# A change to a kernel

A Trainium2 kernel in raw Bass. Each change is traced through the code before it is run; then its result is given, and at the end why.

## The inputs

From the reference program:

~~~python
kernel_name = 'mk_adj_preln_d4_adj_r2_19f644'
~~~

The reference program's inputs, by name, type and shape:

~~~text
x: float32 [8, 1024, 128]
adj: int32 [8, 1024, 1024]
L0_gnn_W: float32 [256, 128]
L0_gnn_b: float32 [128]
L1_gnn_W: float32 [128, 128]
L1_gnn_a: float32 [256, 1]
L2_gnn_W: float32 [128, 128]
L2_gnn_a: float32 [32]
L2_gnn_bias: float32 [128]
L3_gnn_a_0: float32 [128, 1]
L3_gnn_a_1: float32 [128, 1]
L3_gnn_a_2: float32 [128, 1]
L3_gnn_a_3: float32 [128, 1]
~~~

## The kernel

This version passes the check below. Parts that the changes do not touch are left out, as marked.

~~~python
from contextlib import ExitStack
import concourse.bass as bass
from concourse import mybir
ALU = mybir.AluOpType
ACT = mybir.ActivationFunctionType
AX = mybir.AxisListType
F32 = mybir.dt.float32
BF16 = mybir.dt.bfloat16
I32 = mybir.dt.int32
U16 = mybir.dt.uint16
P = 128
EPS = 1e-5
FIRST = 25
HEADS = 8
KINDS = 4
NEG = -float(2 ** 66)
LOWEST = -3.0e38
SLOPE1, SLOPE2, SLOPE3 = 0.4, 0.2, 0.2
PAD = 16
def graph_layers(nc, x, adj, W0, b0, W1, a1, W2, a2, bias2, a3, out):
    B, N, D = x.shape
    T = N // P
    HALF = N // 2
# ... lines 24 to 30 stand in the diff
    GROUPS = ROWS // QUAD
    GROUPS2 = HEADS * T // QUAD
    SLOTS = 2 * HEADS
    A_H0, A_H1, A_PARTS1, A_MASK1, A_H2, A_PARTS2 = 0, 1, 2, 3, 3 + T // 2, 4 + T // 2
    A_S2, A_MASK2 = A_PARTS2 + 1, A_PARTS2 + 2
    A_BACK = A_MASK2 + HEADS * T // 2
    A_H3, A_L3 = A_BACK + 1, A_BACK + 2
# ... lines 38 to 40 left out
    B_MASK2 = B_U2 + HEADS // 2
    B_BACK = B_MASK2 + HEADS * T // 2
# ... lines 43 to 46 left out
    C_L2 = C_U2 + HEADS // 2
# ... lines 48 to 51 left out
    hrows = nc.dram_tensor("hrows", [B * STRIDE, D], F32, kind="Internal").ap()
    x_view = x.rearrange("b (t p) f -> b p t f", p=P)
# ... lines 54 to 58 left out
    with ExitStack() as ctx:
        def sb(name, shape, dt):
            return ctx.enter_context(nc.sbuf_tensor(name, shape, dt))
        def psum(name, shape, dt):
            return ctx.enter_context(nc.psum_tensor(name, shape, dt))
        def sem(name):
            return ctx.enter_context(nc.semaphore(name))
        identity = sb("identity", [P, P], F32)
        identity16 = sb("identity16", [P, P], BF16)
        ones = sb("ones", [P, P], F32)
        ones16 = sb("ones16", [P, 1], BF16)
        zeros = sb("zeros", [PAD, D], F32)
        countdown = sb("countdown", [P, N], U16)
        row_base = sb("row_base", [P, B], F32)
        w0_own = sb("w0_own", [D, D], F32)
        w0_agg = sb("w0_agg", [D, D], F32)
        b0_row = sb("b0_row", [1, D], F32)
        w1 = sb("w1", [D, D], F32)
        w2 = sb("w2", [D, D], F32)
        bias2_cols = sb("bias2_cols", [P, 2], F32)
        a3_cols = sb("a3_cols", [D, KINDS], F32)
        w1_a = sb("w1_a", [D, 2], F32)
        w2_a = sb("w2_a", [D, 2 * HEADS], F32)
        pick = sb("pick", [96, HEADS, P], BF16)
        xg = sb("xg", [P, T, D], F32)
        h = sb("h", [P, T, D], F32)
        hT = sb("hT", [D, N], F32)
        s = sb("s", [P, T, D], F32)
        adj_nat = sb("adj_nat", [P, 2, T, N], BF16)
        adj_turned = sb("adj_turned", [P, T, N], BF16)
        agg = sb("agg", [P, T, D], F32)
        U = sb("U", [P, HEADS, N], F32)
        W = sb("W", [P, SLOTS, N], F32)
        V = sb("V", [P, T, HEADS], F32)
# ... lines 93 to 98 left out
        adj_in = sb("adj_in", [P, 2, N], I32)
        key = sb("key", [P, N], F32)
        top = sb("top", [P, 8 * ROUNDS], F32)
        index = sb("index", [P, 2, FIRST], I32)
        near = sb("near", [P, FIRST, D], F32)
        near_max = sb("near_max", [P, D], F32)
        mask_rows = sb("mask_rows", [P, 2, N], BF16)
        mask_row = mask_rows[:, 0, :]
        su = sb("su", [P, T, HEADS], F32)
        rest = sb("rest", [P, T, HEADS], F32)
        parts = sb("parts", [P, T, 96], BF16)
        part_rows = sb("part_rows", [96, N], BF16)
        peak = sb("peak", [P, 8], F32)
        minus_max = sb("minus_max", [P, 8], F32)
        total = sb("total", [P, 8], F32)
        inv_total = sb("inv_total", [P, 8], F32)
        a1_all = agg[:, 0:2, :].rearrange("p a f -> p (a f)")
        a2_all = agg[:, 2, 0:2 * HID]
        s_now = sb("s_now", [P, D], F32)
        peak3 = sb("peak3", [P, 2], F32)
        minus_max3 = sb("minus_max3", [P, 2], F32)
        total3 = sb("total3", [P, 2], F32)
# ... lines 121 to 126 stand in the diff
        aggT = W[:, 7, :]
        gelu_out = W[:, 0, :]
        sums_turned = [W[:, 8 + q, :] for q in range(2)]
        probsT = [W[:, 4 + q, :].rearrange("p (t i) -> p t i", t=T) for q in range(2)]
        psA = psum("psA", [P, N], F32)
        psB = psum("psB", [P, N], F32)
# ... lines 133 to 145 stand in the diff
        weights_made = sem("weights_made")
        first_var = sem("first_var")
        first_std = sem("first_std")
        first_scale = sem("first_scale")
        first_h = sem("first_h")
        var_ready = sem("var_ready")
        std_ready = sem("std_ready")
        scale_ready = sem("scale_ready")
        h_ready = sem("h_ready")
        hT_ready = sem("hT_ready")
        adj_nat_ready = sem("adj_nat_ready")
        adj_turned_ready = sem("adj_turned_ready")
# ... lines 158 to 163 stand in the diff
        B_full, B_free = sem("B_full"), sem("B_free")
        C_full, C_free = sem("C_full"), sem("C_free")
        O_full, O_free = sem("O_full"), sem("O_free")
        parts_ready = sem("parts_ready")
        part_rows_ready = sem("part_rows_ready")
        u_ready = sem("u_ready")
        masks_ready = sem("masks_ready")
# ... lines 171 to 188 left out
        passed = sem("passed")
        block = ctx.enter_context(nc.Block())
        @block.sync
        def _(sp):
            a1_row = a1.rearrange("n c -> (c n)")
            loads = [
                (w0_own[:], W0[0:D, :]), (w0_agg[:], W0[D:2 * D, :]),
                (b0_row[:], b0.rearrange("(c n) -> c n", c=1)),
                (w1[:], W1), (a1_all, a1_row.partition_broadcast(P)),
                (w2[:], W2), (a2_all, a2.partition_broadcast(P)),
            ]
# ... lines 200 to 227 stand in the diff
                sp.dma_start(h[:], hrows[bass.ds(b * STRIDE, N), :].rearrange("(t p) f -> p t f", p=P))\
                    .then_inc(h_loaded, 16)
            def graph(b, prep):
                if prep:
                    load_adj_tile(b + 1, 0)
                    load_adj_tile(b + 1, 1)
                sp.wait_ge(out_stored, b * 16 + 1)
                sp.sem_inc(passed, 1)
                load_x(b)
                if prep:
                    for t in range(2, T):
                        load_adj_tile(b + 1, t)
                    sp.wait_ge(O_full, b * O_USES + O_USES)
                    sp.sem_inc(passed, 1)
                    load_h(b + 1)
            load_h(0)
            sp.sem_inc(out_stored, 1)
            with sp.Fori(0, B - 1) as b:
                graph(b, True)
            graph(B - 1, False)
            sp.wait_ge(out_stored, B * 16 + 1)
        @block.gpsimd
        def _(pool):
            nc.gpsimd.memset(identity[:], 0.0).then_inc(zeroed, 1)
            nc.gpsimd.memset(identity16[:], 0.0).then_inc(zeroed, 1)
            nc.gpsimd.memset(zeros[:], 0.0).then_inc(zeroed, 1)
            nc.gpsimd.memset(ones[:], 1.0).then_inc(consts_made, 1)
            nc.gpsimd.memset(ones16[:], 1.0).then_inc(consts_made, 1)
            pool.wait_ge(zeroed, 3)
            for m in (identity, identity16):
                nc.gpsimd.affine_select(out=m[:], in_=m[:], compare_op=ALU.not_equal, fill=1.0, base=0,
                                        pattern=[[-1, P]], channel_multiplier=1).then_inc(consts_made, 1)
            nc.gpsimd.memset(bias2_cols[:], 0.0).then_inc(cleared, 1)
            nc.gpsimd.memset(parts[:], 0.0).then_inc(cleared, 1)
            nc.gpsimd.memset(pick[:], 0.0).then_inc(zeroed, 1)
            pool.wait_ge(zeroed, 4)
            for part in range(3):
                pool.wait_ge(consts_made, 4 + part)
                rows = pick[32 * part:32 * part + HEADS, :, :]
                nc.gpsimd.affine_select(out=rows, in_=rows, compare_op=ALU.not_equal, fill=1.0, base=0,
                                        pattern=[[-1, HEADS], [0, P]], channel_multiplier=1).then_inc(consts_made, 1)
            pool.wait_ge(consts_made, 7)
            nc.gpsimd.iota(countdown[:], pattern=[[-1, N]], base=N, channel_multiplier=0,
# ... lines 271 to 291 stand in the diff
            eng.wait_ge(adj_in_loaded[0], (b * (T // 2) + (i + (T - 1)) // 2) * 16)
            eng.wait_ge(adj_in_loaded[1], (b * (T // 2) + (i + (T - 2)) // 2) * 16)
        @block.vector
        def _(dve):
            def norm_stats(xv, ready, made, count, scaled):
                for t in range(T):
                    nc.vector.bn_stats(stats[:, t, :], xv[:, t, :])
                dve.drain()
                for t in range(T):
                    nc.vector.bn_aggr(mean_var[:, t, :], stats[:, t, :])
                dve.drain()
                nc.vector.tensor_scalar(var_eps[:], mean_var[:, :, 1], EPS, None, ALU.add).then_inc(ready, 1)
                dve.wait_ge(made, count)
                nc.vector.reciprocal(rstd[:], std[:])
# ... lines 306 to 333 stand in the diff
                nc.vector.scalar_tensor_tensor(out=key[:], in0=row, scalar=0.0, in1=countdown[:],
                                               op0=ALU.not_equal, op1=ALU.mult).then_inc(adj_keyed, 1)
            def list_round(r):
                dve.drain()
                nc.vector.max(out=top[:, 8 * r:8 * r + 8], in_=key[:])
                if r < ROUNDS - 1:
                    dve.drain()
                    nc.vector.match_replace(out=key[:], in_to_replace=top[:, 8 * r:8 * r + 8],
                                            in_values=key[:], imm_value=0.0)
            def list_index(b, dst):
                dve.drain()
                nc.vector.tensor_scalar(dst.rearrange("p a n -> p (a n)"), top[:, 0:FIRST], -1.0, row_base[:, bass.ds(b, 1)],
                                        ALU.mult, ALU.add).then_inc(index_ready, 1)
            def neighbour_list(b, t, q):
                wait_tile(dve, b, t, q)
                list_keys(adj_in[:, q:q + 1, :])
# ... lines 350 to 361 stand in the diff
                if c == 1:
                    dve.drain()
                    nc.vector.tensor_tensor(row, row, near_max[:], ALU.max).then_inc(agg_ready, 1)
# ... lines 365 to 374 stand in the diff
                dve.wait_ge(O_full, b * O_USES + o_use + 1)
                uv = acc[:, 0:2 * T * heads].rearrange("p (t c h) -> p t c h", t=T, c=2)
                u, v = uv[:, :, 0, :], uv[:, :, 1, :]
                nc.vector.tensor_scalar(V[:, :, 0:heads], v, 1.0 - slope, None, ALU.mult).then_inc(v_ready, 1)
                nc.vector.tensor_scalar(su[:, :, 0:heads], u, slope, None, ALU.mult)
                if layer == 2:
                    nc.vector.tensor_copy(many_kinds[:], acc[0:1, HALF:HALF + 1]).then_inc(many_kinds_ready, 1)
                dve.drain()
                dve.sem_inc(O_free, 1)
                src = su
                for part in range(3):
                    dst = parts[:, :, 32 * part:32 * part + heads]
                    last = nc.vector.tensor_copy(dst, src[:, :, 0:heads])
                    if part < 2:
                        dve.drain()
                        nc.vector.tensor_tensor(rest[:, :, 0:heads], src[:, :, 0:heads], dst, ALU.subtract)
                        dve.drain()
                        src = rest
                last.then_inc(parts_ready, 1)
            def score_row(b, n, slot, a_first, b_first):
# ... lines 395 to 398 left out
                dve.sem_inc(passed, 1)
                col = slot % 8
                nc.vector.tensor_tensor_reduce(out=W[:, slot, :], in0=W[:, slot, :], in1=ps[:], scale=1.0,
                                               scalar=LOWEST, op0=ALU.add, op1=ALU.max,
                                               accum_out=peak[:, col:col + 1]).then_inc(free, 1)
            def shifts(lo):
                nc.vector.tensor_scalar(minus_max[:, lo:lo + 4], peak[:, lo:lo + 4], -1.0, None,
# ... lines 406 to 412 stand in the diff
                dve.wait_ge(x_loaded, b * 16 + 16)
                dve.wait_ge(O_full, b * O_USES + O_L0 + 1)
                nc.vector.scalar_tensor_tensor(out=flat(xg[:]), in0=acc[:], scalar=0.0, in1=flat(xg[:]),
                                               op0=ALU.max, op1=ALU.add).then_inc(x_updated, 1)
                dve.wait_ge(x_updated, b * 4 + 1)
                dve.sem_inc(O_free, 1)
                normalise(b, 1)
                if prep:
                    wait_tile(dve, b + 1, 1, 1)
                    list_keys(adj_in[:, 1:2, :])
                    for r in range(ROUNDS - 1):
                        list_round(r)
                dve.drain()
                dve.wait_ge(C_full, b * C_USES + C_VALUES + 1)
                nc.vector.tensor_tensor(near_max[:], psC[:, 0:P], identity[:], ALU.mult)
                dve.drain()
                nc.vector.reduce_sum(squares[:], near_max[:], AX.X)
                dve.drain()
                nc.vector.tensor_tensor(beyond[:], squares[:], psC[:, P:P + 1], ALU.not_equal).then_inc(beyond_ready, 1)
                dve.drain()
                dve.sem_inc(C_free, 1)
                if prep:
                    list_round(ROUNDS - 1)
                    list_index(b + 1, index[:, 1:2, :])
                split_left(b, 1, SLOPE1, 1, O_V1)
                if prep:
                    max_part(b + 1, 0, 0)
                for g in range(2):
                    for jt in range(4 * g, 4 * g + 4):
# ... lines 442 to 446 left out
                        nc.vector.tensor_scalar(mask_rows[:, jt % 2, :], adj_turned[:, jt, :], 0.0, NEG,
                                                ALU.is_le, ALU.mult).then_inc(masks_ready, 1)
                        if jt >= 4 * g + 1:
                            score_row(b, jt, jt - 1, A_MASK1 + (jt - 1) // 2 + 1, B_MASK1 + (jt - 1) // 2 + 1)
                    if prep and g == 0:
                        max_part(b + 1, 0, 1)
                    jt = 4 * g + 3
                    score_row(b, jt + 1, jt, A_MASK1 + jt // 2 + 1, B_MASK1 + jt // 2 + 1)
                    dve.drain()
                    shifts(4 * g)
                def scale_s1(g):
                    dve.wait_ge(row_probs, b * ROWS + 4 * g + 4)
                    nc.vector.reciprocal(inv_total[:, 4 * g:4 * g + 4], total[:, 4 * g:4 * g + 4])
                    dve.drain()
                    for jt in range(4 * g, 4 * g + 4):
                        last = nc.vector.tensor_scalar(s[:, jt, :], s[:, jt, :], inv_total[:, jt:jt + 1], None,
                                                       ALU.mult)
# ... lines 464 to 466 left out
                for jt in range(T):
                    nc.vector.tensor_scalar(adj_turned[:, jt, :], adj_turned[:, jt, :], 0.0, NEG,
                                            ALU.is_equal, ALU.mult).then_inc(masks_ready, 1)
                scale_s1(1)
                if prep:
                    neighbour_list(b + 1, 2, 0)
                    neighbour_max(b + 1, 1)
# ... lines 474 to 477 left out
                if prep:
                    neighbour_list(b + 1, 3, 1)
                split_left(b, 2, SLOPE2, HEADS, O_V2)
                if prep:
                    neighbour_max(b + 1, 2)
                    neighbour_list(b + 1, 4, 0)
                dve.wait_ge(s_ready, b * 2 + 2)
                def scale_s(jt, lo):
                    dve.wait_ge(row_probs, b * ROWS + jt * HEADS + (T + lo + QUAD))
                    nc.vector.reciprocal(inv_total[:, lo:lo + 4], total[:, lo:lo + 4])
                    dve.drain()
                    dve.wait_ge(row_used, b * ROWS + jt * HEADS + (T + 8 + lo - QUAD))
                    cols = slice(lo * HID, (lo + 4) * HID)
                    nc.vector.tensor_tensor(
                        s_now[:, cols].rearrange("p (h e) -> p h e", h=4),
                        s[:, bass.ds(jt, 1), cols].rearrange("p a (h e) -> p (a h) e", h=4),
                        inv_total[:, lo:lo + 4].unsqueeze(2).to_broadcast([P, 4, HID]), ALU.mult).then_inc(s_scaled, 1)
                def next_list(i, step):
                    if not prep:
                        return
                    if step < 2:
                        max_part(b + 1, i + (T - 5), step)
                    elif step == 2:
                        wait_late_tile(dve, b + 1, i)
                        list_keys(adj_in[:, bass.ds((i + 1) % 2, 1), :])
                    elif step < 3 + ROUNDS:
                        list_round(step - 3)
                        if step == 2 + ROUNDS:
                            list_index(b + 1, index[:, bass.ds((i + 1) % 2, 1), :])
                def score_group(i, k, in_between):
                    jt, lo = i * 2 + k // 2, k % 2 * QUAD
                    for hd in range(lo, lo + QUAD):
                        score_row(b, jt * HEADS + (T + hd + 1), k % 4 * QUAD + hd % QUAD,
# ... lines 511 to 514 left out
                    dve.drain()
# ... lines 516 to 519 left out
                dve.sem_inc(passed, 1)
# ... lines 521 to 529 left out
                for q, (ps, full, count, free) in enumerate(((psA, A_full, b * A_USES + A_BACK + 1, A_free),
# ... lines 531 to 537 left out
                    dve.drain()
                    dve.sem_inc(free, 1)
                dve.sem_inc(x_updated, 1)
# ... lines 541 to 550 left out
                def select(it, q):
                    nat = adj_nat[:, bass.ds(b % 2, 1), bass.ds(it, 1), :].rearrange("p c a n -> p (c a n)")
                    dve.wait_ge(C_full, b * C_USES + it + (C_L3 - 1))
                    nc.vector.tensor_scalar(mask_row, nat, 1.0, NEG, ALU.not_equal, ALU.mult)
                    for k in range(1, KINDS):
                        nc.vector.tensor_scalar(kind_mask[:, k, :], nat, k + 1.0, None, ALU.is_equal)
                    dve.drain()
                    for k in range(KINDS):
# ... lines 559 to 561 left out
                        if k == 0:
                            nc.vector.tensor_tensor(W[:, q, :], ps[:], mask_row, ALU.add).then_inc(free, 1)
                        else:
                            dve.sem_inc(passed, 1)
                            nc.vector.copy_predicated(W[:, q, :], kind_mask[:, k, :], ps[:]).then_inc(free, 1)
                        dve.drain()
                    nc.vector.scalar_tensor_tensor(out=W[:, q, :], in0=W[:, q, :], scalar=SLOPE3, in1=W[:, q, :],
                                                   op0=ALU.mult, op1=ALU.max)
                    dve.drain()
                    nc.vector.reduce_max(peak3[:, q:q + 1], W[:, q, :], AX.X)
                    dve.drain()
                    nc.vector.tensor_scalar(minus_max3[:, q:q + 1], peak3[:, q:q + 1], -1.0, None,
                                            ALU.mult).then_inc(selected, 1)
                def finish_rows(it, q):
                    dve.wait_ge(probs3, b * T + it + 1)
                    nc.vector.reciprocal(inv_total3[:, q:q + 1], total3[:, q:q + 1])
                    dve.drain()
                    dve.wait_ge(O_full, b * O_USES + it + (O_L3 + 1))
                    xt = xg[:, bass.ds(it, 1), :].rearrange("p a f -> p (a f)")
                    nc.vector.scalar_tensor_tensor(out=xt, in0=acc[:, q * HALF:q * HALF + D], scalar=inv_total3[:, q:q + 1],
                                                   in1=xt, op0=ALU.mult, op1=ALU.add).then_inc(O_free, 1)
                def prepare_single(it, half, q):
                    nat = adj_nat[:, bass.ds(b % 2, 1), bass.ds(it, 1), :].rearrange("p c a n -> p (c a n)")
                    full, count = ((A_full, b * A_USES + half + A_L3), (B_full, b * B_USES + half + B_L3))[q]
                    dve.wait_ge(full, count)
                    nc.vector.tensor_scalar(mask_rows[:, q, :], nat, 1.0, NEG, ALU.not_equal, ALU.mult)
                    nc.vector.tensor_scalar(scaledT[:, q, 0, :], hT[:, bass.ds(it * P, P)], a3_cols[:, 0:1], None,
                                            ALU.mult)
                    dve.drain()
                    dve.sem_inc(left_scaled, 1)
                def single_row(it, half, q):
# ... lines 593 to 596 left out
                    dve.sem_inc(passed, 1)
                    nc.vector.tensor_tensor_reduce(out=W[:, q, :], in0=W[:, q, :], in1=ps[:], scale=1.0,
                                                   scalar=LOWEST, op0=ALU.add, op1=ALU.max,
                                                   accum_out=peak3[:, q:q + 1]).then_inc(free, 1)
                    dve.drain()
                    nc.vector.tensor_scalar(minus_max3[:, q:q + 1], peak3[:, q:q + 1], -SLOPE3, None,
                                            ALU.mult).then_inc(selected, 1)
                dve.wait_ge(many_kinds_ready, b + 1)
                dve.sem_inc(passed, 1)
                kinds = dve.value_load(many_kinds[0:1, 0:1], min_val=0, max_val=P)
                with dve.If(kinds == 0):
# ... lines 608 to 610 left out
                    with dve.Fori(0, T // 2 - 1) as pair:
                        it = pair * 2
                        prepare_single(it + 2, pair + 1, 0)
                        single_row(it + 1, pair, 1)
                        finish_rows(it, 0)
                        prepare_single(it + 3, pair + 1, 1)
                        single_row(it + 2, pair + 1, 0)
                        finish_rows(it + 1, 1)
                    single_row(T - 1, T // 2 - 1, 1)
                    if prep:
                        neighbour_max(b + 1, T - 1)
                    finish_rows(T - 2, 0)
                    finish_rows(T - 1, 1)
                    dve.drain()
                    for count in (A_full, A_free, B_full, B_free):
                        dve.sem_inc(count, 2 * T - T // 2)
                with dve.Else():
# ... lines 628 to 630 left out
                    with dve.Fori(0, T // 2 - 1) as pair:
                        it = pair * 2
# ... lines 633 to 639 left out
                    if prep:
                        neighbour_max(b + 1, T - 1)
                    finish_rows(T - 2, 0)
                    finish_rows(T - 1, 1)
                    dve.drain()
                nc.vector.memset(peak[:, 0:1], 0.0).then_inc(x_updated, 1)
            with dve.Fori(0, B - 1) as b:
                graph(b, True)
# ... lines 648 to 654 stand in the diff
                for t in range(T):
                    last = nc.scalar.activation(U[:, b, t * D:(t + 1) * D], W[:, b, t * D:(t + 1) * D], ACT.Relu,
                                                bias=minus_mean[:, t:t + 1], scale=rstd[:, t:t + 1])
                last.then_inc(first_h, 1)
            def take_adj(b, t, q):
                wait_tile(act, b, t, q)
                copy_adj(b, t, adj_in[:, q, :])
            def copy_adj(b, t, tile):
# ... lines 663 to 669 stand in the diff
                    nc.scalar.copy(dst, src).then_inc(ready, 1)
                    act.wait_ge(ready, ready_count)
                    act.sem_inc(free, 1)
                def turn_adj(jt):
                    ps, full, free, uses = ((psB, B_full, B_free, B_USES), (psC, C_full, C_free, C_USES))[jt % 2]
                    turn(full, b * uses + adj_use(jt) + 1, ps[:], adj_turned[:, jt, :], free,
                         adj_turned_ready, b * T + jt + 1)
# ... lines 677 to 694 left out
                def relus(n, slots, slope, u, v_col):
                    for slot in slots:
                        nc.scalar.activation(W[:, slot, :], u(slot), ACT.Relu, bias=v_col(slot),
                                             scale=(1.0 - slope) / slope).then_inc(row_relu, 1)
                def probabilities(group, slots):
                    act.wait_ge(shift_ready, b * GROUPS + group)
                    for slot in slots:
                        col = slot % 8
                        nc.scalar.activation(W[:, slot, :], W[:, slot, :], ACT.Exp, bias=minus_max[:, col:col + 1],
                                             accum_out=total[:, col:col + 1]).then_inc(row_probs, 1)
# ... lines 705 to 715 left out
                turn(B_full, b * B_USES + B_U1 + 1, psB[:], U[:, 0, :], B_free, u_ready, b * (1 + HEADS) + 1)
                act.wait_ge(v_ready, b * 2 + 1)
                relus(0, range(0, T), SLOPE1, lambda q: U[:, 0, :], lambda q: V[:, q, 0:1])
# ... lines 719 to 724 left out
                nc.scalar.activation(gelu_out, acc[:], ACT.Gelu).then_inc(gelu_ready, 1)
                act.wait_ge(gelu_ready, b + 1)
                act.sem_inc(O_free, 1)
# ... lines 728 to 731 left out
                for hd in range(HEADS):
                    ps, full, free, count = ((psB, B_full, B_free, b * B_USES + B_U2 + (hd // 2 + 1)),
                                             (psC, C_full, C_free, b * C_USES + C_U2 + (hd // 2 + 1)))[hd % 2]
                    turn(full, count, ps[:], U[:, hd, :], free, u_ready, b * (1 + HEADS) + (hd + 2))
                turn(A_full, b * A_USES + A_S2 + 1, psA[:], flat(s[:]), A_free, s_ready, b * 2 + 2)
                act.wait_ge(v_ready, b * 2 + 2)
                act.sem_inc(passed, 1)
# ... lines 739 to 742 left out
                def group_relus(i, k):
                    jt, lo = i * 2 + k // 2, k % 2 * QUAD
                    act.wait_ge(row_used, b * ROWS + jt * HEADS + (lo + QUAD))
                    relus(0, group_slots(k), SLOPE2, lambda slot: U[:, slot % HEADS, :],
                          lambda slot: V[:, bass.ds(jt, 1), slot % HEADS:slot % HEADS + 1].rearrange("p a e -> p (a e)"))
                group_relus(0, 0)
                act.sem_inc(passed, 1)
                with act.Fori(0, GROUPS2 // 4 - 1) as i:
# ... lines 751 to 753 left out
                    if prep:
                        wait_late_tile(act, b + 1, i)
                        act.sem_inc(passed, 1)
                        copy_adj(b + 1, i + (T - 3), adj_in[:, bass.ds((i + 1) % 2, 1), :].rearrange("p a n -> p (a n)"))
# ... lines 758 to 762 left out
                for q, (ps, full, count, free) in enumerate(((acc, O_full, b * O_USES + O_L2 + 1, O_free),
# ... lines 764 to 768 left out
                    act.sem_inc(free, 1)
                normalise(3, A_H3)
                def probabilities3(it, q, scale):
                    act.wait_ge(selected, b * T + it + 1)
                    nc.scalar.activation(W[:, q, :], W[:, q, :], ACT.Exp, bias=minus_max3[:, q:q + 1], scale=scale,
# ... lines 774 to 778 left out
                def single_relu(it, half, q):
# ... lines 780 to 783 left out
                    nc.scalar.activation(W[:, q, :], ps[:], ACT.Relu, scale=(1.0 - SLOPE3) / SLOPE3).then_inc(relu3, 1)
                act.wait_ge(many_kinds_ready, b + 1)
                act.sem_inc(passed, 1)
                kinds = act.value_load(many_kinds[0:1, 0:1], min_val=0, max_val=P)
                with act.If(kinds == 0):
# ... lines 789 to 791 left out
                    with act.Fori(0, T // 2 - 1) as pair:
                        it = pair * 2
                        turn_probabilities(it, 0)
                        probabilities3(it + 1, 1, SLOPE3)
                        single_relu(it + 2, pair + 1, 0)
                        turn_probabilities(it + 1, 1)
                        probabilities3(it + 2, 0, SLOPE3)
                        single_relu(it + 3, pair + 1, 1)
# ... lines 800 to 802 left out
                with act.Else():
                    act.sem_inc(relu3, T)
                    with act.Fori(0, T // 2) as pair:
                        for q in range(2):
                            probabilities3(pair * 2 + q, q, 1.0)
                            turn_probabilities(pair * 2 + q, q)
                act.wait_ge(x_updated, b * 4 + 4)
                act.sem_inc(passed, 1)
                act.dma_start(out_view[b], xg[:]).then_inc(out_stored, 16)
            with act.Fori(0, B - 1) as b:
                graph(b, True)
            graph(B - 1, False)
        @block.tensor
        def _(pe):
            for free in (A_free, B_free, C_free, O_free):
# ... lines 818 to 827 stand in the diff
                last.then_inc(full, 1)
            def start_sums(acc, row):
                for t in range(T):
                    mm(acc[:, t * D:(t + 1) * D], ones[0:1, :], row, t * D % HALF == 0, False)
            def graph(b):
                def turn_adj(jt):
                    ps, full, free, uses = ((psB, B_full, B_free, B_USES), (psC, C_full, C_free, C_USES))[jt % 2]
                    pe.wait_ge(free, b * uses + adj_use(jt) + 1)
                    for it in range(T):
                        tile = adj_nat[:, bass.ds(b % 2, 1), it, jt * P:(jt + 1) * P].rearrange("p c n -> p (c n)")
                        last = mm(ps[:, it * P:(it + 1) * P], tile, identity16[:])
# ... lines 839 to 845 left out
                pe.wait_ge(agg_ready, b * T + T)
# ... lines 847 to 850 left out
                start_sums(acc, b0_row[:])
                for t in range(T):
                    mm(acc[:, t * D:(t + 1) * D], hT[:, t * P:(t + 1) * P], w0_own[:], False, False)
                pe.wait_ge(aggT_ready, b + 1)
                for t in range(T):
                    last = mm(acc[:, t * D:(t + 1) * D], aggT[:, t * P:(t + 1) * P], w0_agg[:], False, False)
# ... lines 857 to 867 left out
                def spread(ps, rep, full):
                    for c in range(2):
                        last = mm(ps[:, c * HALF:(c + 1) * HALF], rep, hT[:, c * HALF:(c + 1) * HALF])
                    last.then_inc(full, 1)
                def split_rows(a_use, layer):
                    pe.wait_ge(parts_ready, b * 2 + layer)
                    pe.wait_ge(A_free, b * A_USES + a_use + 1)
                    dst = psA[0:96, 0:HALF].bitcast(BF16)
                    for t in range(T):
                        last = nc.tensor.transpose(dst[:, t * P:(t + 1) * P], parts[:, t, :], identity16[:])
                    last.then_inc(A_full, 1)
                    pe.wait_ge(part_rows_ready, b * 2 + layer)
                def spread_parts(ps, hd, full):
                    for c in range(2):
                        last = mm(ps[:, c * HALF:(c + 1) * HALF], pick[:, hd, :], part_rows[:, c * HALF:(c + 1) * HALF])
                    last.then_inc(full, 1)
                def masked_left(ps, hd, mask, full):
                    for c in range(2):
                        cols = slice(c * HALF, (c + 1) * HALF)
                        mm(ps[:, cols], pick[:, hd, :], part_rows[:, cols], True, False)
                    for c in range(2):
                        cols = slice(c * HALF, (c + 1) * HALF)
                        last = mm(ps[:, cols], identity16[:], mask(cols), False, True)
                    last.then_inc(full, 1)
                def project(ps, weight, full):
                    n = weight.shape[1]
                    for t in range(T):
                        last = mm(ps[:, t * n:(t + 1) * n], hT[:, t * P:(t + 1) * P], weight)
                    last.then_inc(full, 1)
                pe.wait_ge(C_free, b * C_USES + C_VALUES + 1)
                mm(psC[:, 0:P], ones[0:1, :], zeros[0:1, :], True, False)
                pe.sem_inc(passed, 1)
                with pe.Fori(0, T) as jt:
                    for it in range(T):
                        tile = adj_nat[:, bass.ds(b % 2, 1), it, bass.ds(jt * P, P)].rearrange("p c n -> p (c n)")
                        mm(psC[:, 0:P], tile, tile, False, False)
                        last = mm(psC[:, P:P + 1], tile, ones16[:], False, False)
                    last.then_inc(values_summed, 1)
                pe.wait_ge(values_summed, b * T + T)
                pe.sem_inc(C_full, 1)
                turn_h(1, A_H1)
                pe.wait_ge(O_free, b * O_USES + O_V1 + 1)
                project(acc, w1_a[:], O_full)
# ... lines 911 to 915 left out
                def masks1(jt):
# ... lines 917 to 920 left out
                    masked_left(ps, 0, lambda cols: mask_rows[:, jt % 2, cols], full)
# ... lines 922 to 939 left out
                pe.sem_inc(O_full, 1)
# ... lines 941 to 958 left out
                pe.sem_inc(passed, 1)
                def masks(i, k, pair):
                    jt, lo = i * 2 + k // 2, k % 2 * QUAD + pair
                    for hd in range(lo, lo + 2):
                        ps, full, free, uses, first = ((psA, A_full, A_free, A_USES, A_MASK2),
                                                       (psB, B_full, B_free, B_USES, B_MASK2))[hd % 2]
                        pe.wait_ge(free, b * uses + jt * (HEADS // 2) + (first + hd // 2 + 1))
                        masked_left(ps, hd, lambda cols: adj_turned[:, bass.ds(jt, 1), cols]
                                    .rearrange("p a n -> p (a n)"), full)
                def sums(i, k, pair):
                    if pair == 0:
                        pe.wait_ge(s_scaled, b * GROUPS + i * 4 + (k + 3))
                    dst = (acc, psC)[k % 2]
                    for q in range(pair, pair + 2):
                        hd = k % 2 * QUAD + q
# ... lines 974 to 985 left out
                pe.sem_inc(passed, 1)
# ... lines 987 to 996 left out
                pe.sem_inc(O_full, 1)
                pe.sem_inc(C_full, 1)
# ... lines 999 to 1022 left out
                def single_scores(it, half, q):
# ... lines 1024 to 1027 left out
                    for c in range(2):
                        cols = slice(c * HALF, (c + 1) * HALF)
                        mm(ps[:, cols], scaledT[:, q, 0, :], hT[:, cols], True, False)
                    for c in range(2):
                        cols = slice(c * HALF, (c + 1) * HALF)
# ... lines 1033 to 1035 left out
                pe.sem_inc(passed, 1)
# ... lines 1037 to 1075 left out
~~~

## The check

Each version is built for the chip and then run in the instruction-level simulator with its race detector on. The run must end, and the outputs must be finite and agree with the reference within bounds. A version can fail by a data race, a semaphore race, a deadlock, NaN or inf, wrong values, a read of memory that it has not written, or a refusal by the build. The simulator fills memory that was never written with NaN and refuses most reads of bytes that still belong to an earlier tile. The race detector takes semaphore waits and drains, with what follows from them, as order. Queue order serves between TensorE's matmuls and transposes, except in the row-tile case below; on another engine it does not order a compute instruction's write after an earlier compute instruction's read, whatever the distance. It also counts as data races, when nothing orders them, two engines on one PSUM bank and 32-partition quadrant, reads included; two matmuls from different row tiles of one tiling mode into one bank and quadrant; and two Pool instructions in which different Q7 cores both read or both write the same 16 partitions, the cores being counted from each operand's start partition. A wait on an engine's compute instruction covers its earlier compute instructions. Most reads of SBUF or PSUM bytes last written under another tensor's name are refused, padding included.

## Change 1, to the kernel above

~~~diff
--- before.py
+++ after.py
@@ -24,7 +24,7 @@
     HID = D // HEADS
     STRIDE = N + PAD
     ROUNDS = -(-FIRST // 8)
-    PARTS = (range(0, (FIRST + 1) // 2), range((FIRST + 1) // 2, FIRST))
+    PARTS = (range(0, 16), range(16, FIRST))
     LOADS = 7 + HEADS + KINDS
     QUAD = 4
     ROWS = T + HEADS * T
@@ -121,6 +121,10 @@
         inv_total3 = sb("inv_total3", [P, 2], F32)
         squares = sb("squares", [P, 1], F32)
         beyond = sb("beyond", [P, 1], F32)
+        is_long = sb("is_long", [1, 1], F32)
+        long_sum = sb("long_sum", [1, 1], F32)
+        long_lists = sb("long_lists", [1, T], I32)
+        long_sums = sb("long_sums", [1, T], I32)
         many_kinds = sb("many_kinds", [1, 1], I32)
         scaledT = U[:, 0, :].rearrange("p (q k i) -> p q k i", q=2, k=KINDS)
         kind_mask = U[:, 1:3, :].rearrange("p a n -> p (a n)").bitcast(U16).rearrange("p (k n) -> p k n", k=KINDS)
@@ -133,13 +137,16 @@
         psC = psum("psC", [P, N], F32)
         acc = psum("acc", [P, N], F32)
         consts_loaded = sem("consts_loaded")
-        all_x_loaded = sem("all_x_loaded")
-        rows_stored = sem("rows_stored")
+        first_x_loaded = sem("first_x_loaded")
+        other_x_loaded = sem("other_x_loaded")
+        first_rows_stored = sem("first_rows_stored")
+        other_rows_stored = sem("other_rows_stored")
         x_loaded = sem("x_loaded")
         h_loaded = sem("h_loaded")
         adj_in_loaded = [sem(f"adj_in_loaded{q}") for q in range(2)]
         out_stored = sem("out_stored")
         gathered = [sem(f"gathered{c}") for c in range(2)]
+        first_gathered = sem("first_gathered")
         zeroed = sem("zeroed")
         consts_made = sem("consts_made")
         cleared = sem("cleared")
@@ -158,6 +165,9 @@
         adj_keyed = sem("adj_keyed")
         near_used = [sem(f"near_used{c}") for c in range(2)]
         index_ready = sem("index_ready")
+        round_ready = sem("round_ready")
+        long_summed = sem("long_summed")
+        long_ready = sem("long_ready")
         agg_ready = sem("agg_ready")
         aggT_ready = sem("aggT_ready")
         A_full, A_free = sem("A_full"), sem("A_free")
@@ -200,28 +210,36 @@
             loads += [(bias2_cols[32 * (hd % QUAD):32 * (hd % QUAD) + HID, hd // QUAD:hd // QUAD + 1],
                        bias2.rearrange("(n c) -> n c", c=1)[hd * HID:(hd + 1) * HID, :]) for hd in range(HEADS)]
             loads += [(a3_cols[:, k:k + 1], a3[k]) for k in range(KINDS)]
-            sp.wait_ge(cleared, 2)
-            for b in range(B):
-                sp.dma_start(W[:, b, :].rearrange("p (t f) -> p t f", t=T), x_view[b]).then_inc(all_x_loaded, 16)
-            for dst, src in loads:
-                sp.dma_start(dst, src).then_inc(consts_loaded, 16)
             def load_adj_tile(b, t):
                 if not isinstance(b, int) or b * T + t >= 2:
                     sp.wait_ge(adj_keyed, b * T + (t - 1))
                     sp.wait_ge(adj_nat_ready, b * T + (t - 1))
                 sp.dma_start(adj_in[:, t % 2, :], adj[b, t * P:(t + 1) * P, :]).then_inc(adj_in_loaded[t % 2], 16)
+            def stage_x(b, loaded):
+                sp.dma_start(W[:, b, :].rearrange("p (t f) -> p t f", t=T), x_view[b]).then_inc(loaded, 16)
+            def store_rows(b, stored):
+                sp.wait_ge(first_h, b + 1)
+                sp.dma_start(hrows[b * STRIDE:b * STRIDE + N, :].rearrange("(t p) f -> p t f", p=P),
+                             U[:, b, :].rearrange("p (t f) -> p t f", t=T)).then_inc(stored, 16)
+            stage_x(0, first_x_loaded)
             load_adj_tile(0, 0)
             load_adj_tile(0, 1)
-            sp.wait_ge(first_h, B)
-            for b in range(B):
-                sp.dma_start(hrows[b * STRIDE:b * STRIDE + N, :].rearrange("(t p) f -> p t f", p=P),
-                             U[:, b, :].rearrange("p (t f) -> p t f", t=T)).then_inc(rows_stored, 16)
+            sp.wait_ge(cleared, 2)
+            for dst, src in loads:
+                sp.dma_start(dst, src).then_inc(consts_loaded, 16)
+            for b in range(1, B):
+                stage_x(b, other_x_loaded)
+            store_rows(0, first_rows_stored)
             sp.wait_ge(zeroed, 3)
             for b in range(B):
-                sp.dma_start(hrows[b * STRIDE + N:(b + 1) * STRIDE, :], zeros[:]).then_inc(rows_stored, 16)
+                sp.dma_start(hrows[b * STRIDE + N:(b + 1) * STRIDE, :], zeros[:]).then_inc(first_rows_stored, 16)
             for t in range(2, T):
                 load_adj_tile(0, t)
-            sp.wait_ge(rows_stored, 2 * B * 16)
+                store_rows(t - 1, other_rows_stored)
+            for b in range(T - 1, B):
+                store_rows(b, other_rows_stored)
+            sp.wait_ge(first_rows_stored, (1 + B) * 16)
+            sp.wait_ge(other_rows_stored, (B - 1) * 16)
             def load_x(b):
                 sp.dma_start(xg[:], x_view[b]).then_inc(x_loaded, 16)
             def load_h(b):
@@ -271,21 +289,33 @@
                            allow_small_or_imprecise_dtypes=True).then_inc(consts_made, 1)
             nc.gpsimd.iota(row_base[:], pattern=[[STRIDE, B]], base=N, channel_multiplier=0,
                            allow_small_or_imprecise_dtypes=True).then_inc(consts_made, 1)
-            pool.wait_ge(rows_stored, 2 * B * 16)
+            pool.wait_ge(first_rows_stored, (1 + B) * 16)
             for c in range(2):
                 pool.sem_inc(near_used[c], 1)
-            with pool.Fori(0, B * T // 2) as pair:
+            def gather_part(n, q, c, rows, done):
+                pool.wait_ge(near_used[c], n + 1)
+                pool.sem_inc(passed, 1)
+                for k in PARTS[c]:
+                    nc.gpsimd.indirect_dma_start(
+                        out=near[:, k, :], out_offset=None, in_=rows,
+                        in_offset=bass.IndirectOffsetOnAxis(ap=index[:, q, k:k + 1], axis=0)
+                    ).then_inc(done, 16)
+            with pool.Fori(0, T // 2) as pair:
                 for q in range(2):
                     n = pair * 2 + q
                     pool.wait_ge(index_ready, n + 1)
-                    for c, part in enumerate(PARTS):
-                        pool.wait_ge(near_used[c], n + 1)
-                        pool.sem_inc(passed, 1)
-                        for k in part:
-                            nc.gpsimd.indirect_dma_start(
-                                out=near[:, k, :], out_offset=None, in_=hrows,
-                                in_offset=bass.IndirectOffsetOnAxis(ap=index[:, q, k:k + 1], axis=0)
-                            ).then_inc(gathered[c], 16)
+                    gather_part(n, q, 0, hrows[0:STRIDE, :], gathered[0])
+                    long = pool.value_load(long_lists[0:1, bass.ds(n, 1)], min_val=0, max_val=1)
+                    with pool.If(long > 0):
+                        gather_part(n, q, 1, hrows[0:STRIDE, :], first_gathered)
+            pool.wait_ge(other_rows_stored, (B - 1) * 16)
+            pool.sem_inc(passed, 1)
+            with pool.Fori(T // 2, B * T // 2) as pair:
+                for q in range(2):
+                    n = pair * 2 + q
+                    pool.wait_ge(index_ready, n + 1)
+                    gather_part(n, q, 0, hrows, gathered[0])
+                    gather_part(n, q, 1, hrows, gathered[1])
         def wait_tile(eng, b, t, q):
             eng.wait_ge(adj_in_loaded[q], b * (16 * T // 2) + (t - q) * 8 + 16)
         def wait_late_tile(eng, b, i):
@@ -306,28 +336,13 @@
                 dve.drain()
                 nc.vector.scalar_tensor_tensor(out=minus_mean[:], in0=mean_var[:, :, 0], scalar=-1.0,
                                                in1=rstd[:], op0=ALU.mult, op1=ALU.mult).then_inc(scaled, 1)
-            for b in range(B):
-                dve.wait_ge(all_x_loaded, B * 16)
+            def first_stats(b):
                 if b:
+                    dve.wait_ge(other_x_loaded, (B - 1) * 16)
                     dve.wait_ge(first_h, b)
+                else:
+                    dve.wait_ge(first_x_loaded, 16)
                 norm_stats(W[:, b, :].rearrange("p (t f) -> p t f", t=T), first_var, first_std, b + 1, first_scale)
-            dve.wait_ge(consts_loaded, LOADS * 16)
-            dve.wait_ge(consts_made, 9)
-            for col, a_part in ((w1_a[:, 0:1], a1_all[:, 0:D]), (w1_a[:, 1:2], a1_all[:, D:2 * D])):
-                nc.vector.tensor_tensor(key[:, 0:D], w1[:], a_part, ALU.mult)
-                dve.drain()
-                nc.vector.reduce_sum(col, key[:, 0:D], AX.X)
-                dve.drain()
-            for cols, a_part in ((w2_a[:, 0:HEADS], a2_all[:, 0:HID]),
-                                 (w2_a[:, HEADS:2 * HEADS], a2_all[:, HID:2 * HID])):
-                prod = key[:, 0:D].rearrange("p (h e) -> p h e", h=HEADS)
-                for hd in range(HEADS):
-                    nc.vector.tensor_tensor(prod[:, hd, :], w2[:, hd * HID:(hd + 1) * HID], a_part, ALU.mult)
-                dve.drain()
-                nc.vector.reduce_sum(cols, prod, AX.X)
-                dve.drain()
-            dve.drain()
-            nc.vector.memset(peak[:], 0.0).then_inc(weights_made, 1)
             def list_keys(tile):
                 dve.sem_inc(passed, 1)
                 row = tile.rearrange("p a n -> p (a n)")
@@ -350,12 +365,15 @@
                 for r in range(ROUNDS):
                     list_round(r)
                 list_index(b, index[:, q:q + 1, :])
-            def max_part(b, t, c):
+            def max_part(b, t, c, long_tiles=None):
                 row = agg[:, bass.ds(t, 1), :].rearrange("p a f -> p (a f)")
                 part = PARTS[c]
                 size = len(part) * 16
                 dve.drain()
-                dve.wait_ge(gathered[c], b * (T * size) + t * size + size)
+                if long_tiles is not None:
+                    dve.wait_ge(first_gathered, long_tiles * size)
+                else:
+                    dve.wait_ge(gathered[c], (b - c) * (T * size) + t * size + size)
                 nc.vector.reduce_max(row if c == 0 else near_max[:],
                                      near[:, part.start:part.stop, :].rearrange("p k f -> p f k"),
                                      AX.X).then_inc(near_used[c], 1)
@@ -365,10 +383,68 @@
             def neighbour_max(b, t):
                 max_part(b, t, 0)
                 max_part(b, t, 1)
-            neighbour_list(0, 0, 0)
+            def first_list(t):
+                q = t % 2
+                wait_tile(dve, 0, t, q)
+                list_keys(adj_in[:, q:q + 1, :])
+                list_round(0)
+                list_round(1)
+                dve.drain()
+                dve.sem_inc(round_ready, 1)
+                dve.wait_ge(long_summed, t + 1)
+                nc.vector.tensor_scalar(is_long[:], acc[0:1, t:t + 1], 0.0, None, ALU.is_gt)
+                dve.drain()
+                nc.vector.tensor_copy(long_lists[0:1, t:t + 1], is_long[:])
+                nc.vector.tensor_tensor(long_sum[:], long_sum[:], is_long[:], ALU.add)
+                dve.drain()
+                nc.vector.tensor_copy(long_sums[0:1, t:t + 1], long_sum[:]).then_inc(long_ready, 1)
+                dve.wait_ge(long_ready, t + 1)
+                long = dve.value_load(long_lists[0:1, t:t + 1], min_val=0, max_val=1)
+                long_tiles = dve.value_load(long_sums[0:1, t:t + 1], min_val=0, max_val=T)
+                with dve.If(long > 0):
+                    list_round(2)
+                    list_round(3)
+                with dve.Else():
+                    nc.vector.memset(top[:, 16:8 * ROUNDS], 0.0)
+                list_index(0, index[:, q:q + 1, :])
+                return long, long_tiles
+            def first_max(t, long, long_tiles):
+                max_part(0, t, 0)
+                with dve.If(long > 0):
+                    max_part(0, t, 1, long_tiles)
+                with dve.Else():
+                    dve.drain()
+                    dve.sem_inc(near_used[1], 1)
+                    dve.sem_inc(agg_ready, 1)
+            first_stats(0)
+            nc.vector.memset(long_sum[:], 0.0)
+            dve.wait_ge(consts_made, 9)
+            long = first_list(0)
+            dve.wait_ge(consts_loaded, LOADS * 16)
+            dve.wait_ge(consts_made, 9)
+            for col, a_part in ((w1_a[:, 0:1], a1_all[:, 0:D]), (w1_a[:, 1:2], a1_all[:, D:2 * D])):
+                nc.vector.tensor_tensor(key[:, 0:D], w1[:], a_part, ALU.mult)
+                dve.drain()
+                nc.vector.reduce_sum(col, key[:, 0:D], AX.X)
+                dve.drain()
+            for cols, a_part in ((w2_a[:, 0:HEADS], a2_all[:, 0:HID]),
+                                 (w2_a[:, HEADS:2 * HEADS], a2_all[:, HID:2 * HID])):
+                prod = key[:, 0:D].rearrange("p (h e) -> p h e", h=HEADS)
+                for hd in range(HEADS):
+                    nc.vector.tensor_tensor(prod[:, hd, :], w2[:, hd * HID:(hd + 1) * HID], a_part, ALU.mult)
+                dve.drain()
+                nc.vector.reduce_sum(cols, prod, AX.X)
+                dve.drain()
+            dve.drain()
+            nc.vector.memset(peak[:], 0.0).then_inc(weights_made, 1)
             for t in range(1, T):
-                neighbour_list(0, t, t % 2)
-                neighbour_max(0, t - 1)
+                first_stats(t)
+                before, long = long, first_list(t)
+                first_max(t - 1, *before)
+            for b in range(T, B):
+                first_stats(b)
+            first_max(T - 1, *long)
+            dve.wait_ge(other_rows_stored, (B - 1) * 16)
             def normalise(b, layer):
                 norm_stats(xg[:], var_ready, std_ready, b * 3 + layer, scale_ready)
             def split_left(b, layer, slope, heads, o_use):
@@ -406,7 +482,6 @@
                                         ALU.mult).then_inc(shift_ready, 1)
             def update_x(src, b, layer):
                 nc.vector.tensor_tensor(flat(xg[:]), src, flat(xg[:]), ALU.add).then_inc(x_updated, 1)
-            neighbour_max(0, T - 1)
             def graph(b, prep):
                 if prep:
                     neighbour_list(b + 1, 0, 0)
@@ -648,7 +723,7 @@
             graph(B - 1, False)
         @block.scalar
         def _(act):
-            for b in range(B):
+            def first_normalise(b):
                 act.wait_ge(first_var, b + 1)
                 nc.scalar.activation(std[:], var_eps[:], ACT.Sqrt).then_inc(first_std, 1)
                 act.wait_ge(first_scale, b + 1)
@@ -663,7 +738,11 @@
                 dst = adj_nat[:, bass.ds(b % 2, 1), bass.ds(t, 1), :].rearrange("p c a n -> p (c a n)")
                 nc.scalar.copy(dst, tile).then_inc(adj_nat_ready, 1)
             for t in range(T):
+                first_normalise(t)
                 take_adj(0, t, t % 2)
+            for b in range(T, B):
+                first_normalise(b)
+            act.wait_ge(other_rows_stored, (B - 1) * 16)
             def graph(b, prep):
                 def turn(full, count, src, dst, free, ready, ready_count):
                     act.wait_ge(full, count)
@@ -818,10 +897,13 @@
                 pe.sem_inc(free, 1)
             pe.wait_ge(consts_made, 9)
             pe.sem_inc(row_used, 8)
+            def mm(dst, lhsT, rhs, start=True, stop=True):
+                return nc.tensor.matmul(dst, lhsT, rhs, start=start, stop=stop, skip_group_check=True)
+            for t in range(T):
+                pe.wait_ge(round_ready, t + 1)
+                mm(acc[0:1, t:t + 1], top[:, 15:16], ones[:, 0:1]).then_inc(long_summed, 1)
             pe.wait_ge(weights_made, 1)
             pe.wait_ge(consts_loaded, LOADS * 16)
-            def mm(dst, lhsT, rhs, start=True, stop=True):
-                return nc.tensor.matmul(dst, lhsT, rhs, start=start, stop=stop, skip_group_check=True)
             def turn_tiles(dst, src, full):
                 for t in range(T):
                     last = nc.tensor.transpose(dst[:, t * P:(t + 1) * P], src(t), identity[:])
~~~

### Trace

1. Hunks in order.
 - PARTS becomes 16 and 9 slots.
 - New [1,x] tiles `is_long`, `long_sum`, `long_lists`, `long_sums`.
 - Semaphores: `first_/other_x_loaded`, `first_/other_rows_stored`, `first_gathered`, `round_ready`, `long_summed`, `long_ready`.
 - SP prologue reordered, with stores of U rows interleaved with adjacency tiles.
 - Pool gather split: 8 tiles on `hrows[0:STRIDE, :]` with an `If`, then the rest.
 - DVE: `first_stats`, `first_list`, `first_max`, and `max_part` counts; the weight products move between list 0 and list 1.
 - ScalarE: normalise interleaved with `take_adj`, plus one new wait.
 - PE: eight 1x1 matmuls into `acc[0:1, t]`, and `mm` defined earlier.

2. Shapes. `acc` holds T*D columns in [P, N], so D = 128. `split_left` and `col = slot % 8` fit T = 8, N = 1024. `U[:, b, :]` needs B <= 8. Does `first_stats(t)` for t to 7 fit? It needs B >= 8; the last rows of U and W fit B = 8, and `other_rows_stored` then totals 7*16 = 112, the value waited for.

3. Space. Printed tiles in bytes per partition: constants, weights and `pick` 8578; xg, h, hT, s, agg 20480; adj_nat 32768; adj_turned 16384; U 32768; W 65536; V 256; adj_in 8192; key 4096; top and index 328; near 12800; near_max 512; mask_rows 4096; su and rest 512; parts 1536; part_rows 2048; small ones about 684. Sum 211574. The unseen norm scratch is near 384, and the new tiles add 72: about 212030, against about 212,800. Padding small tiles to 32 bytes adds about 350. It fits, narrowly; the left-out lines keep this from being exact.

4. Values. `index = row_base - top` gives N for a zero key, a zero row. If no partition's 16th key exceeds 0, every row has at most 15 neighbours, so slots 16 to 24 would fetch only zero rows. Slot 15 is itself a zero row then, so the max is unchanged. Countdowns sum to at most 131072, positive and exact in fp32. `nc.vector.memset(top[:, 16:8 * ROUNDS], 0.0)` makes the skipped columns written before `list_index`, which drains first. The slice `hrows[0:STRIDE, :]` has 1040 rows and index N = 1024 is inside.

5. PE matmul. lhsT [128,1], rhs [128,1], out [1,1] fp32 in PSUM: legal. `top[:, 15:16]` is written by round 1, then `dve.drain()` and `sem_inc(round_ready)`. Does DVE overwrite it while PE reads? The next write of columns 8:16 follows `wait_ge(long_summed, t + 1)`. Rounds 2 and 3 touch 16:32 only. `ones` is covered by PE's `consts_made` 9.

6. Bank of `acc`. DVE reads `acc[0:1, t]`; PE writes t+1 only at `round_ready` t+2, which follows drains after that read. For t = 7, PE's `start_sums(acc, ...)` follows `wait_ge(agg_ready, b * T + T)`, and the eighth increment follows `first_max(7)`. Ordered.

7. Flags. `is_long` is drained before both readers. `long_sum` is zeroed before the first list. `long_sums` carries `long_ready`, with a drain after `long_lists`, and DVE waits before both value_loads. Pool loads `long_lists[n]` after `index_ready` n+1, emitted later still. Later writes go to other columns.

8. Gather counts. Part 0 adds 256 per tile: tile 0 waits 256, tile 7 waits 2048, tile (1,0) waits 2304. Part 1 uses `(b - c)`: tile (1,0) waits 144 on `gathered[1]`, never incremented in the first phase. In the first phase the wait is `long_tiles * 144`, inclusive of the tile itself. If only tiles 2 and 5 are long, the waits are 144 and 288. The later long gather waits `near_used[1]` 6, which DVE reaches after consuming tile 2 and passing tiles 3 and 4. No early gather can fill the count.

9. `near_used[1]` on a short tile: could the increment precede Pool's initial one? It follows `max_part(0, t, 0)`, hence a gather that Pool issued after it. Increments from `reduce_max` and `sem_inc` are separated by drains. At n = 8 the wait is 9 = 1 + 8. `agg_ready` also gets one per tile in either branch, after a drain on the short path.

10. `index[:, q]` rewritten at t: tile t-2's gathers were waited in `first_max(t-2)`, executed in iteration t-1, before `first_list(t)`. Closed for both parts.

11. Progress. SP issues x0, tiles 0 and 1, constants, the other x, then row 0 after `first_h` 1; that needs only `first_stats(0)` and ScalarE. Zeros need `zeroed` 3. Tile 2 needs keyed 1 and nat 1. `store_rows(1)` needs `first_h` 2: DVE reaches it after list 0 (PE answers) and the weights (constants already issued). `first_h` 3 needs `first_max(0)`, whose Pool wait of 144 = 9*16 is already issued. Middle: `store_rows(4)` waits `first_h` 5, available once list 3 and max 2 end; tile 5 was issued just before it. Last: tile 7 needs keyed 6, from list 5; row 7 needs `first_stats(7)`, after max 5. No cycle.

12. Weights use `key[:, 0:D]` and agg aliases. The last key reader of list 0 is drained in `list_index`; the last reduce is drained before list 1. `agg[:, 0]` is first overwritten in `first_max(0)`, after the weights. Constants are waited for at full count.

13. Reuse of W and U. The removed `rows_stored` wait protected U. DVE and ScalarE now wait `other_rows_stored` 112, covering U[1..7]; through `first_h` 8 it also covers ScalarE's reads of W and the norm scratch. U[:, 0] store is in `first_rows_stored`, which neither waits. Can ScalarE's `turn(... U[:, 0, :] ...)` overtake it? Pool waits 144 before any gather; `gathered[0]` to DVE, `agg_ready` to PE, then layer 0's sums and `O_full` precede layer 1's turn. Closed by that chain. SP's `load_h(0)` waits both.

14. Second-phase Pool gathers read all of `hrows` after `other_rows_stored`. `first_stats` waits `other_x_loaded` at its full 112, and x0 at 16 on its own semaphore. DVE register use for up to sixteen loaded values rests on an allocator the Trainium skill does not describe.

15. No fault was found. The riskiest new access is the unguarded reuse of U[:, 0], closed by Pool's `pool.wait_ge(first_rows_stored, (1 + B) * 16)` and the chain after it; beside it stands `first_gathered`, closed by the inclusive `long_sums`. The remaining doubt is narrow space and registers. The forecast is a pass.

Verdict before the run: it passes the check (chance of passing: 80 in 100).

### Result

The version passed the check.

## Why change 1 passed

A near version failed with a semaphore race:

~~~text
SemaphoreRace: Pool (I-479) increments semaphore 111:gathered1 from 144 to 288 and is not ordered after DVE (I-827)'s wait for it >= 144, which can be met by Pool (I-353) (incremented it to 16), Pool (I-356) (incremented it to 32), Pool (I-359) (incremented it to 48), Pool (I-362) (incremented it to 64), Pool (I-365) (incremented it to 80), Pool (I-368) (incremented it to 96), Pool (I-371) (incremented it to 112), Pool (I-374) (incremented it to 128), Pool (I-377) (incremented it to 144) and also by this update: on hardware the wait may pass after either.
~~~

From that version to this one (the hunks that bear on the fault; 3 others are left out):

~~~diff
--- before.py
+++ after.py
@@ -144,4 +147,5 @@
         out_stored = sem("out_stored")
         gathered = [sem(f"gathered{c}") for c in range(2)]
+        first_gathered = sem("first_gathered")
         zeroed = sem("zeroed")
         consts_made = sem("consts_made")
@@ -289,22 +293,20 @@
             for c in range(2):
                 pool.sem_inc(near_used[c], 1)
-            def gather_part(n, q, c):
+            def gather_part(n, q, c, rows, done):
                 pool.wait_ge(near_used[c], n + 1)
                 pool.sem_inc(passed, 1)
                 for k in PARTS[c]:
                     nc.gpsimd.indirect_dma_start(
-                        out=near[:, k, :], out_offset=None, in_=hrows,
+                        out=near[:, k, :], out_offset=None, in_=rows,
                         in_offset=bass.IndirectOffsetOnAxis(ap=index[:, q, k:k + 1], axis=0)
-                    ).then_inc(gathered[c], 16)
+                    ).then_inc(done, 16)
             with pool.Fori(0, T // 2) as pair:
                 for q in range(2):
                     n = pair * 2 + q
                     pool.wait_ge(index_ready, n + 1)
-                    gather_part(n, q, 0)
-                    long = pool.value_load(long_lists[0:1, bass.ds(n, 1)], min_val=0, max_val=P * N)
+                    gather_part(n, q, 0, hrows[0:STRIDE, :], gathered[0])
+                    long = pool.value_load(long_lists[0:1, bass.ds(n, 1)], min_val=0, max_val=1)
                     with pool.If(long > 0):
-                        gather_part(n, q, 1)
-                    with pool.Else():
-                        pool.sem_inc(gathered[1], 16 * len(PARTS[1]))
+                        gather_part(n, q, 1, hrows[0:STRIDE, :], first_gathered)
             pool.wait_ge(other_rows_stored, (B - 1) * 16)
             pool.sem_inc(passed, 1)
@@ -313,6 +315,6 @@
                     n = pair * 2 + q
                     pool.wait_ge(index_ready, n + 1)
-                    gather_part(n, q, 0)
-                    gather_part(n, q, 1)
+                    gather_part(n, q, 0, hrows, gathered[0])
+                    gather_part(n, q, 1, hrows, gathered[1])
         def wait_tile(eng, b, t, q):
             eng.wait_ge(adj_in_loaded[q], b * (16 * T // 2) + (t - q) * 8 + 16)
@@ -364,10 +366,13 @@
                     list_round(r)
                 list_index(b, index[:, q:q + 1, :])
-            def max_part(b, t, c):
+            def max_part(b, t, c, long_tiles=None):
                 row = agg[:, bass.ds(t, 1), :].rearrange("p a f -> p (a f)")
                 part = PARTS[c]
                 size = len(part) * 16
                 dve.drain()
-                dve.wait_ge(gathered[c], b * (T * size) + t * size + size)
+                if long_tiles is not None:
+                    dve.wait_ge(first_gathered, long_tiles * size)
+                else:
+                    dve.wait_ge(gathered[c], (b - c) * (T * size) + t * size + size)
                 nc.vector.reduce_max(row if c == 0 else near_max[:],
                                      near[:, part.start:part.stop, :].rearrange("p k f -> p f k"),
@@ -388,7 +393,13 @@
                 dve.sem_inc(round_ready, 1)
                 dve.wait_ge(long_summed, t + 1)
-                nc.vector.tensor_copy(long_lists[0:1, t:t + 1], acc[0:1, t:t + 1]).then_inc(long_ready, 1)
+                nc.vector.tensor_scalar(is_long[:], acc[0:1, t:t + 1], 0.0, None, ALU.is_gt)
+                dve.drain()
+                nc.vector.tensor_copy(long_lists[0:1, t:t + 1], is_long[:])
+                nc.vector.tensor_tensor(long_sum[:], long_sum[:], is_long[:], ALU.add)
+                dve.drain()
+                nc.vector.tensor_copy(long_sums[0:1, t:t + 1], long_sum[:]).then_inc(long_ready, 1)
                 dve.wait_ge(long_ready, t + 1)
-                long = dve.value_load(long_lists[0:1, t:t + 1], min_val=0, max_val=P * N)
+                long = dve.value_load(long_lists[0:1, t:t + 1], min_val=0, max_val=1)
+                long_tiles = dve.value_load(long_sums[0:1, t:t + 1], min_val=0, max_val=T)
                 with dve.If(long > 0):
                     list_round(2)
@@ -397,9 +408,9 @@
                     nc.vector.memset(top[:, 16:8 * ROUNDS], 0.0)
                 list_index(0, index[:, q:q + 1, :])
-                return long
-            def first_max(t, long):
+                return long, long_tiles
+            def first_max(t, long, long_tiles):
                 max_part(0, t, 0)
                 with dve.If(long > 0):
-                    max_part(0, t, 1)
+                    max_part(0, t, 1, long_tiles)
                 with dve.Else():
                     dve.drain()
~~~

The change most easily breaks where DVE counts part-1 gathers, now that a first-phase tile may skip them. In the near version a short tile ran `pool.sem_inc(gathered[1], 16 * len(PARTS[1]))` in Pool's `Else`, with no wait on `near_used[1]`. The message's single step from 144 to 288 is 16 * 9, and no other Pool line adds 144 to `gathered[1]` at once, so I-479 is this line for tile 1. The nine steps of 16 up to 144 are tile 0's gathers. DVE's wait for >= 144 for tile 0 could then be met by either, before all of tile 0's rows had landed.

Here a short tile adds nothing on Pool. A long tile adds 144 to `first_gathered`, and only after `pool.wait_ge(near_used[c], n + 1)`. DVE can supply that value only once it has finished the previous tile, by `reduce_max` or by its own `Else`. DVE waits `long_tiles * size`, where `long_sums` counts the long tiles up to and including this one. Each threshold is therefore met by the gathers of the long tiles up to and including this one alone. `gathered[1]` stays at 0 until the second phase, where `(b - c)` makes the first wait 144, and the gather for n = 8 itself needs `near_used[1]` at 9.

The deciding rule comes from the message: an increment that could also meet a wait must be ordered after that wait, or after the increments that the wait counted.

On a chip. No chip run of this version is shown, and a pass in the simulator leaves that open.

The trace in hindsight. The forecast was right. Step 8 decided it: `first_gathered` waits count only long tiles, the tile itself included, and each later gather is held by `near_used[1]`. Step 9 supports it by showing that the `near_used[1]` increment on a short tile comes after Pool's initial one. Step 15 ranked the reuse of `U[:, 0]` ahead of this count, though the near version failed on the part-1 count; it did name `first_gathered` beside it. The pass settles two doubts for this build: the narrow space total of step 3, which estimated left-out norm scratch, and the DVE registers of step 14. It settles neither for other shapes.

To carry over. When a branch lets a producer skip work, check that no skip-path increment can meet the consumer's wait for earlier work. One cure is that the consumer counts only work that was done, as here with `first_gathered`.
